# Start-up and per-pair rescheduling of the two-layer graph kernel: split weight loads, a separate bias-term stage, norm statistics apart from norm application, and work queued behind chosen instructions

A Trainium2 kernel in Tile, reviewed for correctness before it was run.

## The reference

~~~python
import numpy as np
import jax
import jax.numpy as jnp
def _softmax(x, axis=-1):
    return jax.nn.softmax(x, axis=axis)
def _gelu(x):
    return jax.nn.gelu(x, approximate=True)
def _silu(x):
    return jax.nn.silu(x)
def _sigmoid(x):
    return jax.nn.sigmoid(x)
def _layernorm(x, axis=-1, eps=1e-5):
    m = jnp.mean(x, axis=axis, keepdims=True)
    v = jnp.var(x, axis=axis, keepdims=True)
    return (x - m) / jnp.sqrt(v + eps)
def _scatter_add(tgt, idx, src, axis=0):
    return tgt.at[idx].add(src)
def _segment_sum(src, seg, n):
    return jax.ops.segment_sum(src, seg, n)
kernel_name = 'mk_adj_preln_d2_adj_512_bb5bd6'
def setup_inputs(seed: int = 0):
    np.random.seed(seed)
    _w = jnp.asarray
    def _rec_inputs():
        import jax
        import jax.numpy as jnp
        _gk = jax.random.key(seed)
        x = 7.22e-05 + 1 * jax.random.normal(jax.random.fold_in(_gk, 1), (64, 256, 512), jnp.float32)
        _w = (1.0 + jnp.arange(256, dtype=jnp.float32)) ** -0.5
        _w = _w / _w.mean()
        _pij = jnp.clip(0.0625 * _w[:, None] * _w[None, :], 0.0, 1.0)
        _a = jax.random.uniform(jax.random.fold_in(_gk, 2), (64, 256, 256)) < _pij
        _a = jnp.logical_or(_a, jnp.swapaxes(_a, -1, -2))
        _a = jnp.logical_or(_a, jnp.eye(256, dtype=bool))
        _af = _a.astype(jnp.float32)
        _af = _af * jax.random.uniform(jax.random.fold_in(_gk, 3), (64, 256, 256), jnp.float32, 0.05, 1)
        adj = _af
        return x, adj
    x, adj = _rec_inputs()
    def _L0_gnn_setup():
        import jax, jax.numpy as jnp
        import numpy as np
        B, N, D = (8, 2048, 512)
        key = jax.random.key(seed)
        ks = jax.random.split(key, 8)
        scale = 0.5 / np.sqrt(D)
        x = jax.random.normal(ks[0], (B, N, D), dtype=jnp.float32)
        adj = jax.random.uniform(ks[1], (B, N, N), dtype=jnp.float32)
        Wq_w = jax.random.normal(ks[2], (D, D), dtype=jnp.float32) * scale
        Wk_w = jax.random.normal(ks[3], (D, D), dtype=jnp.float32) * scale
        Wv_w = jax.random.normal(ks[4], (D, D), dtype=jnp.float32) * scale
        Wq_b = jnp.zeros((D,), dtype=jnp.float32)
        Wk_b = jnp.zeros((D,), dtype=jnp.float32)
        Wv_b = jnp.zeros((D,), dtype=jnp.float32)
        return {'x': x, 'adj': adj, 'Wq_w': Wq_w, 'Wq_b': Wq_b, 'Wk_w': Wk_w, 'Wk_b': Wk_b, 'Wv_w': Wv_w, 'Wv_b': Wv_b}
    _L0_gnn_all = _L0_gnn_setup()
    _L0_gnn_in = {k: v for k, v in _L0_gnn_all.items() if k in ('Wq_w', 'Wq_b', 'Wk_w', 'Wk_b', 'Wv_w', 'Wv_b', )}
    del _L0_gnn_all
    def _L1_gnn_setup():
        import jax, jax.numpy as jnp
        import numpy as np
        B, N, F_IN, F_OUT = (8, 2048, 512, 512)
        key = jax.random.key(seed)
        k1, k2, k3, k4 = jax.random.split(key, 4)
        X = jax.random.normal(k1, (B, N, F_IN), dtype=jnp.float32)
        A = jax.random.uniform(k2, (B, N, N), dtype=jnp.float32)
        bound = 1.0 / np.sqrt(F_IN)
        W = jax.random.uniform(k3, (F_IN, F_OUT), dtype=jnp.float32, minval=-bound, maxval=bound)
        b = jax.random.uniform(k4, (F_OUT,), dtype=jnp.float32, minval=-bound, maxval=bound)
        return {'X': X, 'A': A, 'W': W, 'b': b}
    _L1_gnn_all = _L1_gnn_setup()
    _L1_gnn_in = {k: v for k, v in _L1_gnn_all.items() if k in ('W', 'b', )}
    del _L1_gnn_all
    return {
        "x": x,
        "adj": adj,
        "L0_gnn_Wq_w": _L0_gnn_in["Wq_w"],
        "L0_gnn_Wq_b": _L0_gnn_in["Wq_b"],
        "L0_gnn_Wk_w": _L0_gnn_in["Wk_w"],
        "L0_gnn_Wk_b": _L0_gnn_in["Wk_b"],
        "L0_gnn_Wv_w": _L0_gnn_in["Wv_w"],
        "L0_gnn_Wv_b": _L0_gnn_in["Wv_b"],
        "L1_gnn_W": _L1_gnn_in["W"],
        "L1_gnn_b": _L1_gnn_in["b"],
    }
def reference(x, adj, L0_gnn_Wq_w, L0_gnn_Wq_b, L0_gnn_Wk_w, L0_gnn_Wk_b, L0_gnn_Wv_w, L0_gnn_Wv_b, L1_gnn_W, L1_gnn_b):
    import jax
    import jax.numpy as jnp
    def _L0_gnn_ref(x, adj, Wq_w, Wq_b, Wk_w, Wk_b, Wv_w, Wv_b):
        import jax, jax.numpy as jnp
        import numpy as np
        B, N, D = (8, 2048, 512)
        query = jnp.einsum('bnd,od->bno', x, Wq_w) + Wq_b
        keyt = jnp.einsum('bnd,od->bno', x, Wk_w) + Wk_b
        value = jnp.einsum('bnd,od->bno', x, Wv_w) + Wv_b
        weight = jnp.einsum('bqd,bkd->bqk', query, keyt)
        weight = adj * jnp.exp(weight)
        weight = weight / jnp.sum(weight, axis=2, keepdims=True)
        return jnp.einsum('bqk,bkd->bqd', weight, value)
    def _L1_gnn_ref(X, A, W, b):
        import jax, jax.numpy as jnp
        import numpy as np
        B, N, F_IN, F_OUT = (8, 2048, 512, 512)
        A_hat = A + jnp.eye(A.shape[-1], dtype=A.dtype)
        d_inv_sqrt = A_hat.sum(axis=-1) ** (-0.5)
        L = A_hat * d_inv_sqrt[:, :, None] * d_inv_sqrt[:, None, :]
        x = X @ W + b
        return jnp.einsum('bij,bjf->bif', L, x)
    h = jnp.maximum(_layernorm(x, axis=-1), 0.0)
    x = x + _L0_gnn_ref(h, adj, L0_gnn_Wq_w, L0_gnn_Wq_b, L0_gnn_Wk_w, L0_gnn_Wk_b, L0_gnn_Wv_w, L0_gnn_Wv_b)
    h = jnp.maximum(_layernorm(x, axis=-1), 0.0)
    x = x + _L1_gnn_ref(h, adj, L1_gnn_W, L1_gnn_b)
    return x
_drawn_inputs = setup_inputs
def setup_inputs(seed=0):
    import zlib
    import numpy as np
    out = dict(_drawn_inputs(seed))
    spreads = {'L0_gnn_Wq_b': (0.0, 0.1), 'L0_gnn_Wk_b': (0.0, 0.1), 'L0_gnn_Wv_b': (0.0, 0.1)}
    factors = {}
    for name, (base, spread) in spreads.items():
        noise = np.random.default_rng([zlib.crc32(name.encode()), seed]).standard_normal(out[name].shape)
        drawn = base * np.exp(spread * noise) if base else spread * noise
        out[name] = jnp.asarray(drawn.astype(out[name].dtype))
    for name, factor in factors.items():
        out[name] = (out[name] * factor).astype(out[name].dtype)
    return out
~~~

## The kernel before

This version passed the check below.

~~~python
from contextlib import ExitStack
import concourse.bass as bass
import concourse.tile as tile
from concourse import mybir
from concourse.bass import ts
from concourse.masks import make_identity
from concourse._compat import with_exitstack
F32 = mybir.dt.float32
AF = mybir.ActivationFunctionType
ALU = mybir.AluOpType
AX = mybir.AxisListType
@with_exitstack
def kernel_body(
    ctx: ExitStack,
    tc: tile.TileContext,
    x: bass.AP,
    adj: bass.AP,
    wq: bass.AP,
    bq: bass.AP,
    wk: bass.AP,
    bk: bass.AP,
    wv: bass.AP,
    bv: bass.AP,
    w1: bass.AP,
    b1: bass.AP,
    out: bass.AP,
):
    nc = tc.nc
    P = 128
    B, N, D = x.shape
    G = 2
    NP = B // G
    NB = N // P
    TB = G * NB
    NT = G * N
    DC = D // P
    HD = D // 2
    EPS = 1e-5
    A11, A12, A22, S1, S2, S3, S4 = range(7)
    const = ctx.enter_context(tc.tile_pool(name="const", bufs=1))
    xp = ctx.enter_context(tc.tile_pool(name="xp", bufs=4))
    ap = ctx.enter_context(tc.tile_pool(name="ap", bufs=3))
    p1 = ctx.enter_context(tc.tile_pool(name="p1", bufs=1))
    p2 = ctx.enter_context(tc.tile_pool(name="p2", bufs=2))
    sm = ctx.enter_context(tc.tile_pool(name="sm", bufs=4))
    dr = ctx.enter_context(tc.tile_pool(name="dr", bufs=2, space=bass.MemoryType.DRAM))
    ps_t = ctx.enter_context(tc.tile_pool(name="ps_t", bufs=2, space=bass.MemoryType.PSUM))
    ps_m = ctx.enter_context(tc.tile_pool(name="ps_m", bufs=6, space=bass.MemoryType.PSUM))
    x_tiles, a_tiles = {}, {}
    def load_x(p):
        x_tiles[p] = xp.tile([P, TB, D], F32, tag="x", name=f"x_{p}")
        nc.sync.dma_start(
            x_tiles[p], x[G * p : G * p + G].rearrange("g (nb p) d -> p (g nb) d", p=P)
        )
    def load_a(p):
        a_tiles[p] = ap.tile([P, TB, N], F32, tag="a", name=f"a_{p}")
        nc.sync.dma_start(
            a_tiles[p], adj[G * p : G * p + G].rearrange("g (nb p) k -> p (g nb) k", p=P)
        )
    wk_rows = p1.tile([P, DC, D], F32, tag="gT", name="wk_rows")
    wq_rows = p1.tile([P, DC, D], F32, tag="yS", name="wq_rows")
    wv_rows = p2.tile([P, DC, D], F32, tag="hT", name="wv_rows")
    w1_set = const.tile([P, 7, 2, HD], F32, tag="w1", name="w1_set")
    w1_21 = p1.tile([P, 2, HD], F32, tag="A2", name="w1_21")
    bqT = const.tile([P, DC], F32, tag="bqT", name="bqT")
    bkT = const.tile([P, DC], F32, tag="bkT", name="bkT")
    bv_all = const.tile([P, D], F32, tag="bv", name="bv_all")
    b1_all = const.tile([P, D], F32, tag="b1", name="b1_all")
    nc.gpsimd.dma_start(bqT, bq.rearrange("(c p) -> p c", p=P))
    nc.gpsimd.dma_start(bkT, bk.rearrange("(c p) -> p c", p=P))
    nc.sync.dma_start(wk_rows, wk.rearrange("(c p) d -> p c d", p=P))
    nc.scalar.dma_start(wq_rows, wq.rearrange("(c p) d -> p c d", p=P))
    load_x(0)
    nc.scalar.dma_start(wv_rows, wv.rearrange("(c p) d -> p c d", p=P))
    load_a(0)
    load_x(1)
    load_a(1)
    nc.scalar.dma_start(bv_all, bv.partition_broadcast(P))
    nc.scalar.dma_start(b1_all, b1.partition_broadcast(P))
    w1_view = w1.rearrange("(j t p) (i f) -> i j p t f", p=P, t=2, f=HD)
    nc.scalar.dma_start(w1_set[:, A11], w1_view[0, 0])
    nc.scalar.dma_start(w1_set[:, A12], w1_view[0, 1])
    nc.scalar.dma_start(w1_21, w1_view[1, 0])
    nc.scalar.dma_start(w1_set[:, A22], w1_view[1, 1])
    load_x(2)
    load_a(2)
    ident = const.tile([P, P], F32, tag="ident", name="ident")
    make_identity(nc, ident)
    ones_sq = const.tile([P, P], F32, tag="ones_sq", name="ones_sq")
    nc.gpsimd.memset(ones_sq, 1.0)
    minus_half = const.tile([P, TB], F32, tag="mhalf", name="minus_half")
    nc.gpsimd.memset(minus_half, -0.5)
    v = const.tile([P, TB, D + 1], F32, tag="v", name="v")
    nc.gpsimd.memset(v[:, :, HD : HD + 1], 1.0)
    m_set = const.tile([P, 7, 2, HD], F32, tag="m", name="m_set")
    v_set = const.tile([P, 7, 2, HD], F32, tag="wv", name="v_set")
    gb = const.tile([P, DC], F32, tag="gb", name="gb")
    c_all = const.tile([P, D], F32, tag="c", name="c_all")
    s0 = const.tile([P, 1], F32, tag="s0", name="s0")
    sub, add, mult = ALU.subtract, ALU.add, ALU.mult
    def weight_sums(w, w21):
        nc.vector.tensor_tensor(w[:, S1], w21, w[:, A22], add)
        nc.vector.tensor_tensor(w[:, S2], w[:, S1], w[:, A11], sub)
        nc.vector.tensor_tensor(w[:, S3], w[:, A11], w21, sub)
        nc.vector.tensor_tensor(w[:, S4], w[:, A12], w[:, S2], sub)
    def half_of(w, w21, i, j):
        return w21 if (i, j) == (1, 0) else w[:, (A11, A12, None, A22)[2 * i + j]]
    def merge_query_key():
        m21 = p1.tile([P, 2, HD], F32, tag="A1", name="m21")
        for dc in range(DC):
            for half in range(2):
                pm = ps_m.tile([P, HD], F32, tag="pm", name=f"pm_mT_{dc}_{half}")
                for oc in range(DC):
                    nc.tensor.matmul(
                        pm,
                        wk_rows[:, oc, ts(dc, P)],
                        wq_rows[:, oc, ts(half, HD)],
                        start=oc == 0,
                        stop=oc == DC - 1,
                    )
                nc.scalar.copy(half_of(m_set, m21, half, dc // 2)[:, dc % 2, :], pm)
        weight_sums(m_set, m21)
        pc = ps_m.tile([P, DC + 1], F32, tag="pm", name="pc_gb")
        for dc in range(DC):
            for oc in range(DC):
                nc.tensor.matmul(
                    pc[:, dc : dc + 1],
                    wq_rows[:, oc, ts(dc, P)],
                    bkT[:, oc : oc + 1],
                    start=oc == 0,
                    stop=oc == DC - 1,
                )
        nc.vector.tensor_copy(gb, pc[:, 0:DC])
        bb = const.tile([P, DC], F32, tag="bb", name="bb")
        nc.vector.tensor_tensor(bb, bqT, bkT, mult)
        bs = const.tile([P, 1], F32, tag="bs", name="bs")
        nc.vector.tensor_reduce(bs, bb, AX.X, add)
        pc = ps_m.tile([P, 1], F32, tag="pm", name="pc_s0")
        nc.tensor.matmul(pc, ones_sq, bs, start=True, stop=True)
        nc.vector.tensor_copy(s0, pc)
        bq_sq = p1.tile([P, DC, P], F32, tag="U2", name="bq_sq")
        pc = ps_m.tile([P, D], F32, tag="pm", name="pc_c")
        for oc in range(DC):
            nc.vector.tensor_scalar(bq_sq[:, oc, :], ones_sq, bqT[:, oc : oc + 1], None, mult)
            nc.tensor.matmul(
                pc, bq_sq[:, oc, :], wk_rows[:, oc, :], start=oc == 0, stop=oc == DC - 1
            )
        nc.scalar.copy(c_all, pc)
    def transpose_value_weight():
        v21 = p1.tile([P, 2, HD], F32, tag="U3", name="v21")
        for dc in range(DC):
            pt = ps_t.tile([P, DC, P], F32, tag="pt", name=f"pt_wv_{dc}")
            for oc in range(DC):
                nc.tensor.transpose(pt[:, oc, :], wv_rows[:, oc, ts(dc, P)], ident)
            flat = pt.rearrange("p c o -> p (c o)")
            for half in range(2):
                nc.vector.tensor_copy(
                    half_of(v_set, v21, half, dc // 2)[:, dc % 2, :], flat[:, ts(half, HD)]
                )
        weight_sums(v_set, v21)
    def inverse_root(src, plus, name):
        s = sm.tile([P, TB], F32, tag="ir_s", name=f"irs_{name}")
        nc.gpsimd.tensor_scalar(s, src, plus, None, add)
        r = sm.tile([P, TB], F32, tag="ir_r", name=f"irr_{name}")
        nc.gpsimd.tensor_tensor(r, s, minus_half, ALU.pow)
        return r
    def normed(p, name, scale=None):
        xt = x_tiles[p]
        mv = sm.tile([P, TB, 2], F32, tag="mv", name=f"mv_{name}")
        for t in range(TB):
            st = sm.tile([P, 6], F32, tag="st", name=f"st_{name}_{t}")
            nc.vector.bn_stats(st, xt[:, t, :])
            nc.vector.bn_aggr(mv[:, t, :], st)
        rd = inverse_root(mv[:, :, 1], EPS, name)
        if scale is not None:
            rs = sm.tile([P, TB], F32, tag="rs", name=f"rs_{name}")
            nc.gpsimd.tensor_tensor(rs, rd, scale, mult)
            rd = rs
        nm = sm.tile([P, TB], F32, tag="nm", name=f"nm_{name}")
        nc.gpsimd.tensor_scalar(nm, mv[:, :, 0], -1.0, None, mult)
        nb = sm.tile([P, TB], F32, tag="nb", name=f"nb_{name}")
        nc.gpsimd.tensor_tensor(nb, nm, rd, mult)
        h = p2.tile([P, TB, D], F32, tag="h", name=f"h_{name}")
        for t in range(TB):
            nc.scalar.activation(
                h[:, t, :], xt[:, t, :], AF.Relu, bias=nb[:, t : t + 1], scale=rd[:, t : t + 1]
            )
        return h
    def key_terms(p, h):
        acc = sm.tile([P, TB], F32, tag="ka", name=f"ka_{p}")
        scratch = p1.tile([P, D], F32, tag="scratch", name=f"hc_{p}")
        for t in range(TB):
            nc.vector.scalar_tensor_tensor(
                scratch, h[:, t, :], 1.0, c_all, mult, mult, accum_out=acc[:, t : t + 1]
            )
        ks = sm.tile([P, TB], F32, tag="ks", name=f"ks_{p}")
        nc.vector.tensor_scalar(ks, acc, s0[:, 0:1], None, add)
        return ks
    def transposed_features(p, h):
        hT = p2.tile([P, DC, NT], F32, tag="hT", name=f"hT_{p}")
        for t in (2, 3, 0, 1):
            pt = ps_t.tile([P, DC, P], F32, tag="pt", name=f"pt_h_{p}_{t}")
            for dc in range(DC):
                nc.tensor.transpose(pt[:, dc, :], h[:, t, ts(dc, P)], ident)
            nc.scalar.copy(hT[:, :, ts(t, P)], pt)
        b11, b12 = hT[:, 0:2, 0:N], hT[:, 0:2, N:NT]
        b21, b22 = hT[:, 2:4, 0:N], hT[:, 2:4, N:NT]
        hS = p1.tile([P, 4, 2, N], F32, tag="hS", name=f"hS_{p}")
        t1, t2, t3, t4 = (hS[:, i] for i in range(4))
        nc.gpsimd.tensor_tensor(t1, b12, b11, sub)
        nc.gpsimd.tensor_tensor(t3, b22, b12, sub)
        nc.gpsimd.tensor_tensor(t2, b22, t1, sub)
        nc.gpsimd.tensor_tensor(t4, b21, t2, sub)
        return hT, (b11, b21, b22, t1, t2, t3, t4)
    def seven_products(name, w, parts, weight_moves, first, u2, c11, u3, c22, c21, c12):
        b11, b21, b22, t1, t2, t3, t4 = parts
        banks = {}
        def product(bank, which, part, start):
            if start:
                banks[bank] = ps_m.tile([P, 2, HD], F32, tag="pm", name=f"pm_{name}_{bank}")
            for r in range(2):
                for dt in range(2):
                    left, right = w[:, which, dt, :], part[:, dt, :]
                    if weight_moves:
                        left, right = right, left
                    nc.tensor.matmul(
                        banks[bank][:, r, :],
                        left[:, ts(r, P)],
                        right,
                        start=start and r == 0 and dt == 0,
                        stop=r == 1 and dt == 1,
                        skip_group_check=True,
                    )
            return banks[bank]
        first(product(0, A11, b11, True))
        u2(product(1, S2, t2, True))
        c11(product(0, A12, b21, False))
        u3(product(1, S3, t3, False))
        c22(product(2, S1, t1, True))
        c21(product(1, A22, t4, False))
        return c12(product(2, S4, b22, False))
    def temp(tag, name):
        return p1.tile([P, 2, HD], F32, tag=tag, name=f"{tag}_{name}")
    def key_side(p, parts):
        gT = p1.tile([P, DC, NT], F32, tag="gT", name=f"gT_{p}")
        a1, a2, s2, s3 = (temp(tag, f"g{p}") for tag in ("A1", "A2", "U2", "U3"))
        def biased(dst, pm, half):
            for r in range(2):
                nc.scalar.activation(
                    dst[:, r, :],
                    pm[:, r, :],
                    AF.Identity,
                    bias=gb[:, 2 * half + r : 2 * half + r + 1],
                )
        def first(pm):
            biased(a1, pm, 0)
            biased(a2, pm, 1)
        def block(i, g):
            return gT[:, 2 * i : 2 * i + 2, ts(g, N)]
        seven_products(
            f"g_{p}",
            m_set,
            parts,
            False,
            first=first,
            u2=lambda pm: nc.vector.tensor_tensor(s2, pm, a1, add),
            c11=lambda pm: biased(block(0, 0), pm, 0),
            u3=lambda pm: nc.vector.tensor_tensor(s3, pm, a2, add),
            c22=lambda pm: nc.vector.tensor_tensor(block(1, 1), pm, s3, add),
            c21=lambda pm: nc.vector.tensor_tensor(block(1, 0), pm, a2, add),
            c12=lambda pm: nc.vector.tensor_tensor(block(0, 1), pm, s2, add),
        )
        return gT
    def values(p, parts):
        a1, s2, s3 = (temp(tag, f"v{p}") for tag in ("A1", "U2", "U3"))
        def block(i, g):
            return v[:, 2 * g : 2 * g + 2, i * (HD + 1) : i * (HD + 1) + HD]
        return seven_products(
            f"v_{p}",
            v_set,
            parts,
            True,
            first=lambda pm: nc.scalar.copy(a1, pm),
            u2=lambda pm: nc.vector.tensor_tensor(s2, pm, a1, add),
            c11=lambda pm: nc.scalar.copy(block(0, 0), pm),
            u3=lambda pm: nc.vector.tensor_tensor(s3, pm, a1, add),
            c22=lambda pm: nc.vector.tensor_tensor(block(1, 1), pm, s3, add),
            c21=lambda pm: nc.vector.tensor_tensor(block(1, 0), pm, a1, add),
            c12=lambda pm: nc.vector.tensor_tensor(block(0, 1), pm, s2, add),
        )
    def transposed_adjacency(p):
        a = a_tiles[p]
        aT = p2.tile([P, TB, N], F32, tag="aT", name=f"aT_{p}")
        for g in range(G):
            pt = ps_t.tile([P, NB, N], F32, tag="pt", name=f"pt_a_{p}_{g}")
            for kb in range(NB):
                for qb in range(NB):
                    nc.tensor.transpose(
                        pt[:, kb, ts(qb, P)], a[:, g * NB + qb, ts(kb, P)], ident
                    )
            nc.scalar.copy(aT[:, g * NB : (g + 1) * NB, :], pt)
        return aT
    def attend(p, hT, gT, ks, aT):
        xt = x_tiles[p]
        wT = p1.tile([P, TB, N], F32, tag="wT", name=f"wT_{p}")
        for g in range(G):
            pm = ps_m.tile([P, NB, N], F32, tag="pm", name=f"pm_s_{p}_{g}")
            for kb in range(NB):
                for oc in range(DC):
                    nc.tensor.matmul(
                        pm[:, kb, :],
                        gT[:, oc, ts(g * NB + kb, P)],
                        hT[:, oc, ts(g, N)],
                        start=oc == 0,
                        stop=oc == DC - 1,
                    )
            rows = slice(g * NB, (g + 1) * NB)
            for kb in range(NB):
                t = g * NB + kb
                nc.scalar.activation(wT[:, t, :], pm[:, kb, :], AF.Exp, bias=ks[:, t : t + 1])
            nc.vector.tensor_tensor(wT[:, rows, :], wT[:, rows, :], aT[:, rows, :], mult)
        for g in range(G):
            for qb in range(NB):
                t = g * NB + qb
                rsum = sm.tile([P, 1], F32, tag="rsum", name=f"rsum_{p}_{t}")
                for half in range(2):
                    width = HD + 1 - half
                    lo = half * (HD + 1)
                    pm = ps_m.tile([P, HD + 1], F32, tag="pm", name=f"pm_o_{p}_{t}_{half}")
                    for kb in range(NB):
                        nc.tensor.matmul(
                            pm[:, 0:width],
                            wT[:, g * NB + kb, ts(qb, P)],
                            v[:, g * NB + kb, lo : lo + width],
                            start=kb == 0,
                            stop=kb == NB - 1,
                        )
                    if half == 0:
                        nc.vector.reciprocal(rsum, pm[:, HD : HD + 1])
                    xh = xt[:, t, ts(half, HD)]
                    nc.vector.scalar_tensor_tensor(xh, pm[:, 0:HD], rsum, xh, mult, add)
    def degrees(p):
        a = a_tiles[p]
        deg = sm.tile([P, TB], F32, tag="deg", name=f"deg_{p}")
        nc.vector.tensor_reduce(deg, a, AX.X, add)
        d = inverse_root(deg, 1.0, f"d{p}")
        flat = dr.tile([NT], F32, tag="drow", name=f"dflat_{p}")
        nc.sync.dma_start(flat.rearrange("(t p) -> p t", p=P), d)
        row = p2.tile([P, NT], F32, tag="drow", name=f"drow_{p}")
        nc.sync.dma_start(row, flat.partition_broadcast(P))
        return d, row
    def weighted_degrees(p, d, row):
        a = a_tiles[p]
        s = sm.tile([P, TB], F32, tag="s", name=f"s_{p}")
        scratch = p1.tile([P, D], F32, tag="scratch", name=f"ad_{p}")
        for t in range(TB):
            nc.vector.scalar_tensor_tensor(
                scratch[:, 0:N],
                a[:, t, :],
                1.0,
                row[:, ts(t // NB, N)],
                mult,
                mult,
                accum_out=s[:, t : t + 1],
            )
        nc.vector.tensor_tensor(s, s, d, add)
        ds = sm.tile([P, TB], F32, tag="ds", name=f"ds_{p}")
        nc.vector.tensor_tensor(ds, s, d, mult)
        return ds
    def convolve(p, h, aT, d, ds):
        xt = x_tiles[p]
        for t in range(TB):
            nc.vector.scalar_tensor_tensor(
                xt[:, t, :], b1_all, ds[:, t : t + 1], xt[:, t, :], mult, add
            )
        yS = p1.tile([P, 7, 2, N], F32, tag="yS", name=f"yS_{p}")
        b11, b21, b22, t1, t2, t3, t4 = parts = [yS[:, i] for i in range(7)]
        def aggregate(fh, g):
            pm = ps_m.tile([P, 2, N], F32, tag="pm", name=f"pm_l_{p}_{g}_{fh}")
            for fi in range(2):
                for jb in range(NB):
                    nc.tensor.matmul(
                        pm[:, fi, :],
                        h[:, g * NB + jb, ts(2 * fh + fi, P)],
                        aT[:, g * NB + jb, :],
                        start=jb == 0,
                        stop=jb == NB - 1,
                    )
            return pm
        nc.scalar.copy(b11, aggregate(0, 0))
        pm12 = aggregate(0, 1)
        nc.vector.tensor_tensor(t1, pm12, b11, sub)
        pm22 = aggregate(1, 1)
        nc.scalar.copy(b22, pm22)
        nc.vector.tensor_tensor(t2, pm22, t1, sub)
        nc.vector.tensor_tensor(t3, b22, pm12, sub)
        pm21 = aggregate(1, 0)
        nc.scalar.copy(b21, pm21)
        nc.vector.tensor_tensor(t4, pm21, t2, sub)
        a1, a2, s2, s3 = (temp(tag, f"w{p}") for tag in ("A1", "A2", "U2", "U3"))
        def block(i, g):
            return xt[:, 2 * g : 2 * g + 2, ts(i, HD)]
        def scaled(dst, pm, g, plus=None):
            for r in range(2):
                dr_ = d[:, 2 * g + r : 2 * g + r + 1]
                if plus is None:
                    nc.scalar.mul(dst[:, r, :], pm[:, r, :], dr_)
                else:
                    nc.vector.scalar_tensor_tensor(
                        dst[:, r, :], pm[:, r, :], dr_, plus[:, r, :], mult, add
                    )
        def into(i, g, pm, more=None):
            if more is not None:
                nc.gpsimd.tensor_tensor(block(i, g), block(i, g), more, add)
            if pm is not None:
                scaled(block(i, g), pm, g, block(i, g))
        def first(pm):
            scaled(a1, pm, 1)
            scaled(a2, pm, 0)
            into(1, 0, None, a2)
        def u2(pm):
            scaled(s2, pm, 1, a1)
            into(0, 1, None, s2)
        def c22(pm):
            into(1, 1, pm)
            into(1, 1, None, s3)
        seven_products(
            f"w_{p}",
            w1_set,
            parts,
            True,
            first=first,
            u2=u2,
            c11=lambda pm: into(0, 0, pm),
            u3=lambda pm: scaled(s3, pm, 1, a1),
            c22=c22,
            c21=lambda pm: into(1, 0, pm),
            c12=lambda pm: into(0, 1, pm),
        )
        rows = out[G * p : G * p + G].rearrange("g (nb p) d -> p (g nb) d", p=P)
        if p == NP - 1:
            for g in range(G):
                nc.sync.dma_start(rows[:, 2 * g : 2 * g + 2, :], xt[:, 2 * g : 2 * g + 2, :])
        else:
            nc.sync.dma_start(rows, xt)
    feats, terms, deg, parts, keys, aTs, ds, second = {}, {}, {}, {}, {}, {}, {}, {}
    def prepare(p):
        h = normed(p, f"a{p}")
        feats[p] = h
        terms[p] = key_terms(p, h)
        deg[p] = degrees(p)
    def add_value_bias(p):
        for t in range(TB):
            xh = x_tiles[p][:, t, :]
            nc.gpsimd.tensor_tensor(xh, xh, bv_all, add)
    def turn(p):
        parts[p] = transposed_features(p, feats[p])
        aTs[p] = transposed_adjacency(p)
    def project(p):
        keys[p] = key_side(p, parts[p][1])
        if p == 0:
            transpose_value_weight()
        last = values(p, parts[p][1])
        with tc.issue_after(last.ins):
            ds[p] = weighted_degrees(p, *deg[p])
    def first_layer(p):
        attend(p, parts[p][0], keys[p], terms[p], aTs[p])
        for t in range(TB):
            diag = aTs[p][:, t, ts(t % NB, P)]
            last = nc.gpsimd.tensor_tensor(diag, diag, ident, add)
        if p + 1 < NP:
            with tc.issue_after(last.ins):
                add_value_bias(p + 1)
        second[p] = normed(p, f"b{p}", deg[p][0])
    def second_layer(p):
        convolve(p, second[p], aTs[p], deg[p][0], ds[p])
    merge_query_key()
    prepare(0)
    turn(0)
    add_value_bias(0)
    project(0)
    weight_sums(w1_set, w1_21)
    prepare(1)
    turn(1)
    for p in range(NP):
        first_layer(p)
        if p + 1 < NP:
            project(p + 1)
        if p + 3 < NP:
            load_x(p + 3)
            load_a(p + 3)
        if p + 2 < NP:
            prepare(p + 2)
        if p == NP - 1:
            second_layer(p - 1)
        if p != NP - 2:
            second_layer(p)
        if p + 2 < NP:
            turn(p + 2)
_INS = [
    "x",
    "adj",
    "L0_gnn_Wq_w",
    "L0_gnn_Wq_b",
    "L0_gnn_Wk_w",
    "L0_gnn_Wk_b",
    "L0_gnn_Wv_w",
    "L0_gnn_Wv_b",
    "L1_gnn_W",
    "L1_gnn_b",
]
_OUTS = [((64, 256, 512), "float32")]
def kernel(**inputs):
    import numpy as _np
    import concourse.bacc as _bacc
    import concourse.tile as _tile
    from concourse import mybir as _mybir
    from concourse.bass_utils import run_bass_kernel_spmd as _run
    nc = _bacc.Bacc("TRN2", target_bir_lowering=False, num_devices=1)
    arrays, args = {}, []
    for name in _INS:
        a = _np.ascontiguousarray(inputs[name])
        arrays[f"in_{name}_dram"] = a
        args.append(nc.dram_tensor(f"in_{name}_dram", a.shape, _mybir.dt.from_np(a.dtype), kind="ExternalInput").ap())
    for i, (shape, dtype) in enumerate(_OUTS):
        dt = _mybir.dt.from_np(_np.dtype(dtype))
        args.append(nc.dram_tensor(f"out_{i}_dram", shape, dt, kind="ExternalOutput").ap())
    with _tile.TileContext(nc) as tc:
        kernel_body(tc, *args)
    r = _run(nc, [arrays], core_ids=[0])
    got = tuple(r.results[0][f"out_{i}_dram"] for i in range(len(_OUTS)))
    return got[0]
~~~

## The change

The change aims to shorten the start-up and fill gaps between the layers. The query and key weights arrive in column halves, so the merged matrix can begin sooner; the layer-1 weights move to the GpSimd queue; the bias-derived terms become a stage of their own after the first transposes. The norm is split into statistics (`scale_offset`, `measure`) and application (`normed`). `project` takes callbacks that trace the next normalisation behind the first evacuation of each product group through `tc.issue_after`, and the layer-1 weight sums are queued behind the first value projection.

~~~diff
--- before.py
+++ after.py
@@ -67,32 +67,36 @@
     bv_all = const.tile([P, D], F32, tag="bv", name="bv_all")
     b1_all = const.tile([P, D], F32, tag="b1", name="b1_all")
     nc.gpsimd.dma_start(bqT, bq.rearrange("(c p) -> p c", p=P))
     nc.gpsimd.dma_start(bkT, bk.rearrange("(c p) -> p c", p=P))
-    nc.sync.dma_start(wk_rows, wk.rearrange("(c p) d -> p c d", p=P))
-    nc.scalar.dma_start(wq_rows, wq.rearrange("(c p) d -> p c d", p=P))
+    for half in range(2):
+        cols = slice(half * HD, (half + 1) * HD)
+        nc.sync.dma_start(
+            wk_rows[:, :, cols], wk[:, cols].rearrange("(c p) d -> p c d", p=P)
+        )
+        nc.scalar.dma_start(
+            wq_rows[:, :, cols], wq[:, cols].rearrange("(c p) d -> p c d", p=P)
+        )
     load_x(0)
     nc.scalar.dma_start(wv_rows, wv.rearrange("(c p) d -> p c d", p=P))
     load_a(0)
     load_x(1)
     load_a(1)
-    nc.scalar.dma_start(bv_all, bv.partition_broadcast(P))
-    nc.scalar.dma_start(b1_all, b1.partition_broadcast(P))
-    w1_view = w1.rearrange("(j t p) (i f) -> i j p t f", p=P, t=2, f=HD)
-    nc.scalar.dma_start(w1_set[:, A11], w1_view[0, 0])
-    nc.scalar.dma_start(w1_set[:, A12], w1_view[0, 1])
-    nc.scalar.dma_start(w1_21, w1_view[1, 0])
-    nc.scalar.dma_start(w1_set[:, A22], w1_view[1, 1])
-    load_x(2)
-    load_a(2)
     ident = const.tile([P, P], F32, tag="ident", name="ident")
     make_identity(nc, ident)
     ones_sq = const.tile([P, P], F32, tag="ones_sq", name="ones_sq")
     nc.gpsimd.memset(ones_sq, 1.0)
     minus_half = const.tile([P, TB], F32, tag="mhalf", name="minus_half")
     nc.gpsimd.memset(minus_half, -0.5)
     v = const.tile([P, TB, D + 1], F32, tag="v", name="v")
     nc.gpsimd.memset(v[:, :, HD : HD + 1], 1.0)
+    nc.gpsimd.dma_start(bv_all, bv.partition_broadcast(P))
+    w1_view = w1.rearrange("(j t p) (i f) -> i j p t f", p=P, t=2, f=HD)
+    nc.gpsimd.dma_start(w1_set[:, A11], w1_view[0, 0])
+    nc.gpsimd.dma_start(w1_set[:, A12], w1_view[0, 1])
+    nc.gpsimd.dma_start(w1_21, w1_view[1, 0])
+    nc.gpsimd.dma_start(w1_set[:, A22], w1_view[1, 1])
+    nc.gpsimd.dma_start(b1_all, b1.partition_broadcast(P))
     m_set = const.tile([P, 7, 2, HD], F32, tag="m", name="m_set")
     v_set = const.tile([P, 7, 2, HD], F32, tag="wv", name="v_set")
     gb = const.tile([P, DC], F32, tag="gb", name="gb")
     c_all = const.tile([P, D], F32, tag="c", name="c_all")
@@ -106,10 +110,10 @@
     def half_of(w, w21, i, j):
         return w21 if (i, j) == (1, 0) else w[:, (A11, A12, None, A22)[2 * i + j]]
     def merge_query_key():
         m21 = p1.tile([P, 2, HD], F32, tag="A1", name="m21")
-        for dc in range(DC):
-            for half in range(2):
+        for half, dcs in ((0, (0, 1)), (1, (0, 1)), (0, (2, 3)), (1, (2, 3))):
+            for dc in dcs:
                 pm = ps_m.tile([P, HD], F32, tag="pm", name=f"pm_mT_{dc}_{half}")
                 for oc in range(DC):
                     nc.tensor.matmul(
                         pm,
@@ -119,8 +123,9 @@
                         stop=oc == DC - 1,
                     )
                 nc.scalar.copy(half_of(m_set, m21, half, dc // 2)[:, dc % 2, :], pm)
         weight_sums(m_set, m21)
+    def bias_terms():
         pc = ps_m.tile([P, DC + 1], F32, tag="pm", name="pc_gb")
         for dc in range(DC):
             for oc in range(DC):
                 nc.tensor.matmul(
@@ -163,9 +168,9 @@
         nc.gpsimd.tensor_scalar(s, src, plus, None, add)
         r = sm.tile([P, TB], F32, tag="ir_r", name=f"irr_{name}")
         nc.gpsimd.tensor_tensor(r, s, minus_half, ALU.pow)
         return r
-    def normed(p, name, scale=None):
+    def scale_offset(p, name, scale=None):
         xt = x_tiles[p]
         mv = sm.tile([P, TB, 2], F32, tag="mv", name=f"mv_{name}")
         for t in range(TB):
             st = sm.tile([P, 6], F32, tag="st", name=f"st_{name}_{t}")
@@ -179,12 +184,18 @@
         nm = sm.tile([P, TB], F32, tag="nm", name=f"nm_{name}")
         nc.gpsimd.tensor_scalar(nm, mv[:, :, 0], -1.0, None, mult)
         nb = sm.tile([P, TB], F32, tag="nb", name=f"nb_{name}")
         nc.gpsimd.tensor_tensor(nb, nm, rd, mult)
+        return rd, nb
+    def normed(p, name, rd, nb):
         h = p2.tile([P, TB, D], F32, tag="h", name=f"h_{name}")
         for t in range(TB):
             nc.scalar.activation(
-                h[:, t, :], xt[:, t, :], AF.Relu, bias=nb[:, t : t + 1], scale=rd[:, t : t + 1]
+                h[:, t, :],
+                x_tiles[p][:, t, :],
+                AF.Relu,
+                bias=nb[:, t : t + 1],
+                scale=rd[:, t : t + 1],
             )
         return h
     def key_terms(p, h):
         acc = sm.tile([P, TB], F32, tag="ka", name=f"ka_{p}")
@@ -197,21 +208,22 @@
         nc.vector.tensor_scalar(ks, acc, s0[:, 0:1], None, add)
         return ks
     def transposed_features(p, h):
         hT = p2.tile([P, DC, NT], F32, tag="hT", name=f"hT_{p}")
-        for t in (2, 3, 0, 1):
+        for t in (0, 1, 2, 3) if p == 0 else (2, 3, 0, 1):
             pt = ps_t.tile([P, DC, P], F32, tag="pt", name=f"pt_h_{p}_{t}")
             for dc in range(DC):
                 nc.tensor.transpose(pt[:, dc, :], h[:, t, ts(dc, P)], ident)
             nc.scalar.copy(hT[:, :, ts(t, P)], pt)
         b11, b12 = hT[:, 0:2, 0:N], hT[:, 0:2, N:NT]
         b21, b22 = hT[:, 2:4, 0:N], hT[:, 2:4, N:NT]
         hS = p1.tile([P, 4, 2, N], F32, tag="hS", name=f"hS_{p}")
         t1, t2, t3, t4 = (hS[:, i] for i in range(4))
-        nc.gpsimd.tensor_tensor(t1, b12, b11, sub)
-        nc.gpsimd.tensor_tensor(t3, b22, b12, sub)
-        nc.gpsimd.tensor_tensor(t2, b22, t1, sub)
-        nc.gpsimd.tensor_tensor(t4, b21, t2, sub)
+        eng = nc.vector if p == 0 else nc.gpsimd
+        eng.tensor_tensor(t1, b12, b11, sub)
+        eng.tensor_tensor(t2, b22, t1, sub)
+        eng.tensor_tensor(t3, b22, b12, sub)
+        eng.tensor_tensor(t4, b21, t2, sub)
         return hT, (b11, b21, b22, t1, t2, t3, t4)
     def seven_products(name, w, parts, weight_moves, first, u2, c11, u3, c22, c21, c12):
         b11, b21, b22, t1, t2, t3, t4 = parts
         banks = {}
@@ -240,22 +252,25 @@
         c21(product(1, A22, t4, False))
         return c12(product(2, S4, b22, False))
     def temp(tag, name):
         return p1.tile([P, 2, HD], F32, tag=tag, name=f"{tag}_{name}")
-    def key_side(p, parts):
+    def key_side(p, parts, then):
         gT = p1.tile([P, DC, NT], F32, tag="gT", name=f"gT_{p}")
         a1, a2, s2, s3 = (temp(tag, f"g{p}") for tag in ("A1", "A2", "U2", "U3"))
         def biased(dst, pm, half):
             for r in range(2):
-                nc.scalar.activation(
+                last = nc.scalar.activation(
                     dst[:, r, :],
                     pm[:, r, :],
                     AF.Identity,
                     bias=gb[:, 2 * half + r : 2 * half + r + 1],
                 )
+            return last
         def first(pm):
             biased(a1, pm, 0)
-            biased(a2, pm, 1)
+            last = biased(a2, pm, 1)
+            with tc.issue_after(last.ins):
+                then()
         def block(i, g):
             return gT[:, 2 * i : 2 * i + 2, ts(g, N)]
         seven_products(
             f"g_{p}",
@@ -270,18 +285,22 @@
             c21=lambda pm: nc.vector.tensor_tensor(block(1, 0), pm, a2, add),
             c12=lambda pm: nc.vector.tensor_tensor(block(0, 1), pm, s2, add),
         )
         return gT
-    def values(p, parts):
+    def values(p, parts, then):
         a1, s2, s3 = (temp(tag, f"v{p}") for tag in ("A1", "U2", "U3"))
         def block(i, g):
             return v[:, 2 * g : 2 * g + 2, i * (HD + 1) : i * (HD + 1) + HD]
+        def first(pm):
+            last = nc.scalar.copy(a1, pm)
+            with tc.issue_after(last.ins):
+                then()
         return seven_products(
             f"v_{p}",
             v_set,
             parts,
             True,
-            first=lambda pm: nc.scalar.copy(a1, pm),
+            first=first,
             u2=lambda pm: nc.vector.tensor_tensor(s2, pm, a1, add),
             c11=lambda pm: nc.scalar.copy(block(0, 0), pm),
             u3=lambda pm: nc.vector.tensor_tensor(s3, pm, a1, add),
             c22=lambda pm: nc.vector.tensor_tensor(block(1, 1), pm, s3, add),
@@ -443,55 +462,73 @@
                 nc.sync.dma_start(rows[:, 2 * g : 2 * g + 2, :], xt[:, 2 * g : 2 * g + 2, :])
         else:
             nc.sync.dma_start(rows, xt)
     feats, terms, deg, parts, keys, aTs, ds, second = {}, {}, {}, {}, {}, {}, {}, {}
+    norms = {}
+    def measure(p):
+        norms[p] = scale_offset(p, f"a{p}")
+        deg[p] = degrees(p)
     def prepare(p):
-        h = normed(p, f"a{p}")
-        feats[p] = h
-        terms[p] = key_terms(p, h)
-        deg[p] = degrees(p)
+        feats[p] = normed(p, f"a{p}", *norms[p])
+        terms[p] = key_terms(p, feats[p])
     def add_value_bias(p):
         for t in range(TB):
             xh = x_tiles[p][:, t, :]
             nc.gpsimd.tensor_tensor(xh, xh, bv_all, add)
     def turn(p):
         parts[p] = transposed_features(p, feats[p])
         aTs[p] = transposed_adjacency(p)
-    def project(p):
-        keys[p] = key_side(p, parts[p][1])
+    def project(p, then_g, then_v):
+        keys[p] = key_side(p, parts[p][1], then_g)
         if p == 0:
             transpose_value_weight()
-        last = values(p, parts[p][1])
+        last = values(p, parts[p][1], then_v)
         with tc.issue_after(last.ins):
             ds[p] = weighted_degrees(p, *deg[p])
+        return last.ins
     def first_layer(p):
         attend(p, parts[p][0], keys[p], terms[p], aTs[p])
         for t in range(TB):
             diag = aTs[p][:, t, ts(t % NB, P)]
             last = nc.gpsimd.tensor_tensor(diag, diag, ident, add)
         if p + 1 < NP:
             with tc.issue_after(last.ins):
                 add_value_bias(p + 1)
-        second[p] = normed(p, f"b{p}", deg[p][0])
+        norms[p] = scale_offset(p, f"b{p}", deg[p][0])
     def second_layer(p):
         convolve(p, second[p], aTs[p], deg[p][0], ds[p])
+    def finish_second_norm(p):
+        second[p] = normed(p, f"b{p}", *norms[p])
     merge_query_key()
+    measure(0)
     prepare(0)
     turn(0)
+    bias_terms()
     add_value_bias(0)
-    project(0)
-    weight_sums(w1_set, w1_21)
-    prepare(1)
+    def first_rounds():
+        measure(1)
+        prepare(1)
+        load_x(2)
+        load_a(2)
+    last = project(0, lambda: None, first_rounds)
+    with tc.issue_after(last):
+        weight_sums(w1_set, w1_21)
     turn(1)
     for p in range(NP):
         first_layer(p)
+        if p + 2 < NP:
+            measure(p + 2)
         if p + 1 < NP:
-            project(p + 1)
+            project(
+                p + 1,
+                lambda: finish_second_norm(p),
+                lambda: prepare(p + 2) if p + 2 < NP else None,
+            )
+        else:
+            finish_second_norm(p)
         if p + 3 < NP:
             load_x(p + 3)
             load_a(p + 3)
-        if p + 2 < NP:
-            prepare(p + 2)
         if p == NP - 1:
             second_layer(p - 1)
         if p != NP - 2:
             second_layer(p)
~~~

## The check

The check is the build for the chip, then a run in the instruction-level simulator with its race detector on. The run must end, and the outputs must be finite and agree with the reference within bounds. The ways it can end:

A. it passes
B. a data race: two accesses to the same memory (SBUF, PSUM or DRAM) that nothing orders, a PSUM bank conflict among them
C. a semaphore race: a wait that different increments can meet, or an increment or clear that is not ordered with a wait and can change what the wait sees
D. deadlock or hang: instructions wait on each other for ever, whether the build finds the cycle, the simulator stops, or the run times out
E. NaN or inf turns up in an output or on the way
F. wrong values: finite, but they differ from the reference by more than the check allows
G. a read of memory that was never written or still holds another tile's data, or an access out of bounds
H. the build refuses the kernel: no space, an operand or instruction that the hardware rules do not allow, or a check of the builder such as low-precision accumulation
I. the chip stops the program with an error

## The review, before the run

**Slot order in p1 (bufs=1), the highest risk.** `w1_21` carries `tag="A2"` and is first written by the GpSimd DMA at start-up. The next tile of that tag is `a2` of `key_side(0)`, written by `biased(a2, pm, 1)`. That write needs `w1_21` released, and the release waits for every accessor, including `weight_sums(w1_set, w1_21)`.

Before the change those sums were traced after `project(0)` but depended only on the weight DMAs. The scheduler could therefore run them early and free the slot. They now sit under `with tc.issue_after(last):`, where `last` is the final Vector add (`c12`) of `values(0)`. All four sums are Vector instructions, so each gets an edge to that add.

The chain can be followed from there:
- `c12` of `values(0)` reads `v_set` products, and `v_set` needs `v21`.
- `v21` has tag U3, whose previous tile is `s3` of `key_side(0)`.
- `s3` is written by `tensor_tensor(s3, pm, a2, add)`, so it needs `a2`.
- `a2` needs the A2 slot, which waits for `w1_21`, which waits for the sums, which wait for `c12`.

U2 closes a second loop. The `s2` of `values(0)` needs the `s2` of `key_side(0)` released by its `c12`. The S4 matmul of that `c12` shares bank 2 with `c22`, which reads `s3`. With one slot per tag no legal order exists, and the scheduler should find this at build.

**Read before write.** `prepare(0)` calls `key_terms(0)`, which reads `c_all` and `s0`. Both are now written only in `bias_terms()`, traced after `turn(0)`. Dependencies follow trace order, so the reads have no producer and the later writes are ordered behind them. If the build got through, `ks` would come from unwritten memory and reach the Exp bias. If the builder refuses a read of a tile without a slot, this shows before the deadlock. `gb` is safe, because `key_side(0)` comes after `bias_terms()`.

**Checked and found safe.**
- The wk/wq halves cover columns 0:256 and 256:512 of every row chunk. The reordered merge loop visits all eight (half, dc) pairs once.
- gT: `wk_rows` is last read in `bias_terms`, traced before `gT_0`. yS: `wq_rows` is last read there too, before `yS_0`.
- U2: `bq_sq` precedes `s2` of `key_side(0)`. hT: `wv_rows` is freed by `transpose_value_weight`, before `hT_1` needs the second slot, apart from the cycle above.
- x has four slots and a has three. `load_x(2)` and `load_a(2)` are traced in `first_rounds`, before `measure(2)`.
- `bv_all` is written by DMA before `add_value_bias(0)`; `b1_all` before `convolve`.
- The swap of t2 and t3 keeps the data dependencies: t2 needs t1, t3 does not. Vector replaces GpSimd for p == 0 on SBUF operands only.
- `norms[p]` is overwritten for layer two only after `prepare(p)` has used it. The `measure(p + 2)` call writes a different key.
- The lambdas over `p` run inside the same trip.
- PSUM stays at 2 + 6 banks. The shared-bank products keep `start` only on the first matmul of each bank, as in the passing version.
- The arithmetic is otherwise unchanged, so tolerance is not a concern.

The place that deserves least trust is `with tc.issue_after(last): weight_sums(w1_set, w1_21)` against the shared tag A2, followed by `bias_terms()` placed after `prepare(0)`.

Chances: A 2%, B 1%, C 1%, D 62%, E 4%, F 1%, G 23%, H 5%, I 1%.

Forecast: D

## The result

The version deadlocked.

~~~text
DeadlockException: Deadlock detected!
Tile a_3_776 (needed by I-777, InstDMACopy from kernel.py::57) is waiting for a slot of tag 'a' of pool 'ap' (bufs=3); all of that tag's slots are held by a_0_99, a_1_103, a_2_442.
Tile x_4_1150 (needed by I-1151, InstDMACopy from kernel.py::52) is waiting for a slot of tag 'x' of pool 'xp' (bufs=4); all of that tag's slots are held by x_0_96, x_1_101, x_2_440, x_3_774.
Tile A2_g0_309 (needed by I-319, InstActivation from kernel.py::261) is waiting for a slot of tag 'A2' of pool 'p1' (bufs=1); all of that tag's slots are held by w1_21_85.
Tile pt_wv_2_369 (needed by I-370, InstMatmult from kernel.py::159) is waiting for a slot of tag 'pt' of pool 'ps_t' (bufs=2); all of that tag's slots are held by pt_wv_0_355, pt_wv_1_362.
If the tiles on a line above must be live at the same time, raise bufs= for their tag or give some of them another tag.
  line 565, in kernel: with _tile.TileContext(nc) as tc:
~~~

## The repair

A later version passed the same check. Against the failing version:

~~~diff
--- before.py
+++ after.py
@@ -61,7 +61,7 @@
     wq_rows = p1.tile([P, DC, D], F32, tag="yS", name="wq_rows")
     wv_rows = p2.tile([P, DC, D], F32, tag="hT", name="wv_rows")
     w1_set = const.tile([P, 7, 2, HD], F32, tag="w1", name="w1_set")
-    w1_21 = p1.tile([P, 2, HD], F32, tag="A2", name="w1_21")
+    w1_21 = p1.tile([P, 2, HD], F32, tag="wT", name="w1_21")
     bqT = const.tile([P, DC], F32, tag="bqT", name="bqT")
     bkT = const.tile([P, DC], F32, tag="bkT", name="bkT")
     bv_all = const.tile([P, D], F32, tag="bv", name="bv_all")
@@ -122,7 +122,8 @@
                         start=oc == 0,
                         stop=oc == DC - 1,
                     )
-                nc.scalar.copy(half_of(m_set, m21, half, dc // 2)[:, dc % 2, :], pm)
+                copy = nc.scalar.copy if dc < 2 else nc.vector.tensor_copy
+                copy(half_of(m_set, m21, half, dc // 2)[:, dc % 2, :], pm)
         weight_sums(m_set, m21)
     def bias_terms():
         pc = ps_m.tile([P, DC + 1], F32, tag="pm", name="pc_gb")
@@ -272,7 +273,7 @@
                 then()
         def block(i, g):
             return gT[:, 2 * i : 2 * i + 2, ts(g, N)]
-        seven_products(
+        last = seven_products(
             f"g_{p}",
             m_set,
             parts,
@@ -285,7 +286,7 @@
             c21=lambda pm: nc.vector.tensor_tensor(block(1, 0), pm, a2, add),
             c12=lambda pm: nc.vector.tensor_tensor(block(0, 1), pm, s2, add),
         )
-        return gT
+        return gT, last.ins
     def values(p, parts, then):
         a1, s2, s3 = (temp(tag, f"v{p}") for tag in ("A1", "U2", "U3"))
         def block(i, g):
@@ -357,7 +358,8 @@
                     if half == 0:
                         nc.vector.reciprocal(rsum, pm[:, HD : HD + 1])
                     xh = xt[:, t, ts(half, HD)]
-                    nc.vector.scalar_tensor_tensor(xh, pm[:, 0:HD], rsum, xh, mult, add)
+                    last = nc.vector.scalar_tensor_tensor(xh, pm[:, 0:HD], rsum, xh, mult, add)
+        return last.ins
     def degrees(p):
         a = a_tiles[p]
         deg = sm.tile([P, TB], F32, tag="deg", name=f"deg_{p}")
@@ -469,7 +471,8 @@
         deg[p] = degrees(p)
     def prepare(p):
         feats[p] = normed(p, f"a{p}", *norms[p])
-        terms[p] = key_terms(p, feats[p])
+        if p > 0:
+            terms[p] = key_terms(p, feats[p])
     def add_value_bias(p):
         for t in range(TB):
             xh = x_tiles[p][:, t, :]
@@ -478,15 +481,17 @@
         parts[p] = transposed_features(p, feats[p])
         aTs[p] = transposed_adjacency(p)
     def project(p, then_g, then_v):
-        keys[p] = key_side(p, parts[p][1], then_g)
+        keys[p], last = key_side(p, parts[p][1], then_g)
         if p == 0:
             transpose_value_weight()
+            with tc.issue_after(last):
+                measure(1)
         last = values(p, parts[p][1], then_v)
         with tc.issue_after(last.ins):
             ds[p] = weighted_degrees(p, *deg[p])
         return last.ins
     def first_layer(p):
-        attend(p, parts[p][0], keys[p], terms[p], aTs[p])
+        attended = attend(p, parts[p][0], keys[p], terms[p], aTs[p])
         for t in range(TB):
             diag = aTs[p][:, t, ts(t % NB, P)]
             last = nc.gpsimd.tensor_tensor(diag, diag, ident, add)
@@ -494,6 +499,9 @@
             with tc.issue_after(last.ins):
                 add_value_bias(p + 1)
         norms[p] = scale_offset(p, f"b{p}", deg[p][0])
+        if p + 2 < NP:
+            with tc.issue_after(attended):
+                measure(p + 2)
     def second_layer(p):
         convolve(p, second[p], aTs[p], deg[p][0], ds[p])
     def finish_second_norm(p):
@@ -503,9 +511,9 @@
     prepare(0)
     turn(0)
     bias_terms()
+    terms[0] = key_terms(0, feats[0])
     add_value_bias(0)
     def first_rounds():
-        measure(1)
         prepare(1)
         load_x(2)
         load_a(2)
@@ -515,8 +523,6 @@
     turn(1)
     for p in range(NP):
         first_layer(p)
-        if p + 2 < NP:
-            measure(p + 2)
         if p + 1 < NP:
             project(
                 p + 1,
~~~

## Which parts matter

Each of these was run through the same check:

- only the part of the repair at lines 64 to 64 (from `w1_21 = p1.tile([P, 2, HD], F32, tag="A2", name="w1_21")`) of the failing version: read memory that it had not written, or went out of bounds ("RuntimeError: Attempt to read data for sbuf tensor c_all_125 (id: 26) accessed memory that's uninitialized")
- only the part of the repair at lines 125 to 275 (from `nc.scalar.copy(half_of(m_set, m21, half, dc // 2)[:, dc % 2, :], pm)`) of the failing version: deadlocked, as before
- only the part of the repair at lines 472 to 484 (from `terms[p] = key_terms(p, feats[p])`) of the failing version: was refused by the build ("ValueError: too many values to unpack (expected 2) /   line 569, in kernel: kernel_body(tc, *args) /   line 515, in kernel_body: last = project(0, lambda: None, first_rounds)")
- the repair without its part at lines 64 to 64 (from `w1_21 = p1.tile([P, 2, HD], F32, tag="A2", name="w1_21")`) of the failing version: deadlocked, as before
- the repair without its part at lines 288 to 360 (from `return gT`) of the failing version: was refused by the build ("ValueError: too many values to unpack (expected 2) /   line 571, in kernel: kernel_body(tc, *args) /   line 519, in kernel_body: last = project(0, lambda: None, first_rounds)")

## Why

**The fault.** Two lines of the failing version, far apart, make a cycle over one slot. `w1_21 = p1.tile([P, 2, HD], F32, tag="A2", name="w1_21")` puts a weight quarter in tag A2 of `p1`, which has `bufs=1`. The change then puts the tile's last readers, `weight_sums(w1_set, w1_21)`, under `with tc.issue_after(last):`. Here `last` is the closing Vector add (`c12`) of `values(0)`. All four sums are Vector instructions, so each gets an edge to that add.

**Order of events.** In code order `w1_21_85` comes first: its DMA fills the tile at start-up, and it holds the slot. `A2_g0_309`, the `a2` of `key_side(0)`, is written later, by `biased(a2, pm, 1)`. It waits until every accessor of `w1_21` is done, the sums included.

The sums wait for `c12` of `values(0)`. That add reads a product of `v_set[S4]`, which `weight_sums(v_set, v21)` derives from `v21`. `v21` has tag U3, where the `s3` of `key_side(0)` comes before it in code order, and tiles of one tag are first written in that order. That `s3` is written by `tensor_tensor(s3, pm, a2, add)`, so it needs `a2`. The cycle is closed.

**The other lines of the message follow from it.**
- For `dc` 0 and 1, `transpose_value_weight` copies half 1 into `v21`, since `half_of` returns `w21` for (1, 0). Those copies cannot run, so `pt_wv_0` and `pt_wv_1` keep both `pt` slots and `pt_wv_2` waits.
- `a_3` is loaded in trip p = 0. It needs `a_0`, which `weighted_degrees(0)` still reads, and that call is also queued behind `c12` of `values(0)`.
- `x_4` is loaded in trip p = 1. It needs `x_0`, which `convolve(0)` still uses, and `convolve(0)` needs the layer-1 sums.

The version before used the same tag and passed. Its sums had no edge to `values(0)`, only dependencies on the weight DMAs, so they could be placed before `a2`.

**What removes it.** The tag line decides. Moving `w1_21` to `tag="wT"` as the only change ended the deadlock, and the repair without that line deadlocked as before. It is a cure: the next wT tile is written in `attend(0)`, and nothing that the sums wait for needs that tile. The wT slot is also large enough: `[P, TB, N]` is 1024 floats per partition against 512.

**A second fault lay behind the first.** With the tag alone changed, the run stopped on an uninitialised read of `c_all`. `prepare(0)` traces `key_terms(0)`, which reads `c_all` and `s0`, before `bias_terms()` writes them. The guard `if p > 0:` and the line `terms[0] = key_terms(0, feats[0])` after `bias_terms()` put the writer first.

**What has no part in either fault.** The choice of `copy` by `dc`, the values returned from `key_side` and `attend`, and the moved `measure` calls touch neither A2 nor `c_all`; by the code they only reschedule work. The part with the `copy` choice, run alone, still deadlocked. Two further runs failed on unpacking because half of an interface change was missing, so they say nothing about the faults.

**Not settled.** Whether the tag line and the moved `key_terms(0)` suffice together, without the rescheduling, was not run.

## On a chip

The deadlock stops the build, so no program exists for a chip to run. With the deadlock removed, the second fault would reach one: by the code, `key_terms(0)` would take whatever SBUF held in place of `c_all` and `s0`, and the result would feed the bias of the Exp. No run on a chip is shown.

## The review in hindsight

The forecast was right. The deciding step was to ask, for tag A2 with one slot, which tile is written next after `w1_21` and what the release of `w1_21` now waits for. The review then followed `c12` back through `v21`, tag U3 and `s3` to `a2`. It also saw why the earlier version escaped: its sums "depended only on the weight DMAs". The tool's A2 line and the two runs on the tag line bear this out.

The early read of `c_all` was found as well, and the run with only the tag changed confirmed it. One point stayed open there: "If the builder refuses a read of a tile without a slot, this shows before the deadlock." The order was the other way round. The deadlock came out at build, and the read showed only once the deadlock was gone. The review did not follow the cycle to the `pt`, `a` and `x` lines of the message, but these are consequences and do not change the letter.

## What to carry to other kernels

When a change queues existing work behind a chosen instruction, list the tiles that this work reads last and the tags they hold. With `bufs=1`, check that the chosen instruction does not depend, through other tags as well, on the next tile of any of those tags. When a function is split and one half is moved later, check every reader of what that half writes. One fault can hide another: here the uninitialised read appeared only after the deadlock was removed.
